# A change to a kernel

A Trainium2 kernel in raw Bass for eight cores. Each change is traced through the code before it is run; then its result is given, and at the end why.

## The inputs

The reference program's inputs, by name, type and shape, before any split over the cores:

~~~text
L0_attn_a_x: float32 [4, 512, 256]
L0_attn_a_qkv_w: float32 [16, 48]
L0_attn_a_conv_w0: float32 [8, 1, 3, 3]
L0_attn_a_conv_b0: float32 [8]
L0_attn_a_conv_w1: float32 [8, 1, 3, 3]
L0_attn_a_conv_b1: float32 [8]
L0_attn_a_proj_w: float32 [16, 16]
L0_attn_a_proj_b: float32 [16]
L0_attn_a_ln_w: float32 [16]
L0_attn_a_ln_b: float32 [16]
L0_attn_b_w_qkv: float32 [768, 256]
L0_attn_b_b_qkv: float32 [768]
L0_ffn_gate_W_packed: int32 [2048, 128]
L0_ffn_gate_scales: float32 [2048, 8]
L0_ffn_up_W_packed: int32 [2048, 128]
L0_ffn_up_scales: float32 [2048, 8]
L0_ffn_down_W_packed: int32 [256, 1024]
L0_ffn_down_scales: float32 [256, 64]
~~~

## The kernel

This version passes the check below. Parts that the changes do not touch are left out, as marked.

~~~python
from contextlib import ExitStack
import numpy as np
import concourse.bass as bass
from concourse import mybir
P = 128
CORES = 8
PAIR = 2
ROWS, D = 512, 256
RT = ROWS // P
OWN = ROWS // PAIR
QT = OWN // P
GRP = 32
OGRP = GRP // PAIR
KT = D // P
CH = 16
HCH = CH // 2
WIN = 8
# ... lines 18 to 23 left out
NH, HD = 16, 16
# ... lines 25 to 28 left out
EPS = 1e-5
# ... lines 30 to 34 left out
MAX_EXP = 8
MQK, MKQ = 2 * P, P // PAIR
# ... lines 37 to 39 left out
C_COS = C_MKQ + MKQ
C_SIN = C_COS + ROWS
C_BOTH = C_SIN + ROWS
# ... lines 43 to 55 left out
constants_set clock_words_set blocks_ready second_blocks_ready conv_bias_ready conv_bias_projected conv_bias_taken
raw_scales_in scale_max_ready scale_max_turned scale_max_spread scale_max_all scale_max_taken
var_ready rstd_ready xn_ready xt_ready xt_evacuated xt_lo_ready
dve_chain pool_chain
# ... lines 60 to 66 stand in the diff
b_qk_projected b_rope_sum b_rope_ready b_hi_ready b_lo_ready b_max_row_in
b_picked b_picked_out b_spilled0 b_spilled1 b_spilled2 b_spilled3 b_stacked0 b_stacked1 b_heads_set
b_v_ready b_v_out b_vhi_ready b_vlo_ready b_qk_ready b_max_taken b_max_scaled b_max_t_ready b_max_hi b_max_lo
b_max_in0 b_max_in1 b_kq_ready b_exp_ready b_phi_ready b_plo_ready b_plo_shared b_av_done
# ... lines 71 to 75 left out
def program(nc, x, x_rows, a_qkv_blocks, a_shifted_blocks, a_proj_blocks, a_taps, a_conv_bias, a_proj_w, a_rows,
            b_qkv_t, b_bias_t, bv_row, ring_rows, head_picks, gate_words, gate_scale_t, up_words,
            up_scale_t, down_words, down_scale_t, consts, scratch, spill, out):
    f32, f16, bf16, i32 = mybir.dt.float32, mybir.dt.float16, mybir.dt.bfloat16, mybir.dt.int32
# ... lines 80 to 82 left out
    AX = mybir.AxisListType
    ctx = ExitStack()
    with ctx:
        def sb(name, shape, dt=f32):
            return ctx.enter_context(nc.sbuf_tensor(name, shape, dt))
# ... lines 88 to 94 left out
        cos_t = con[:, C_COS:C_COS + ROWS]
        sin_t = con[:, C_SIN:C_SIN + ROWS]
        both_parts = con[:, C_BOTH:C_BOTH + OUT]
        masks = sb("masks", [P, P + MQK + MKQ], bf16)
        eye_bf, mask_qk, mask_kq = masks[:, 0:P], masks[:, P:P + MQK], masks[:, P + MQK:P + MQK + MKQ]
# ... lines 100 to 130 left out
        half_neg = sb("half_neg", [P, RT])
        row_memory = sb("row_memory", [P, 4 * RT * D])
        X, xn = (row_memory[:, n * RT * D:(n + 1) * RT * D].rearrange("p (j d) -> p j d", j=RT) for n in range(2))
# ... lines 134 to 145 left out
        def part(shape, dt=f32):
            n = int(np.prod(shape[1:]))
            size = n * mybir.dt.size(dt) // 4
            at = arena_at[0]
            arena_at[0] = at + size
            assert arena_at[0] <= TEMPS_AT + 3 * RT * D
            v = arena[0:shape[0], at:at + size]
            if dt != f32:
                v = v.bitcast(dt)
            names = "abcd"[:len(shape) - 1]
            if len(names) == 1:
                return v
            return v.rearrange(f"p ({' '.join(names)}) -> p {' '.join(names)}",
                               **{k: n for k, n in zip(names, shape[1:])})
# ... lines 160 to 164 left out
            def link(ins):
                count[0] += 1
                ins.then_inc(sem, 1)
                eng.wait_ge(sem, count[0])
            return link
        def ln_gather(dve, link, tiles):
# ... lines 171 to 174 left out
            nc.vector.tensor_scalar(veps[:, here], mv[:, here, 1], EPS, 2.0 ** (-2 * X_EXP), ALU.add, ALU.mult
                                    ).then_inc(s["var_ready"], 1)
        def ln_root(pool, tiles, n=0):
            pool.wait_ge(s["var_ready"], n + 1)
            here = slice(tiles[0], tiles[-1] + 1)
            nc.gpsimd.tensor_tensor(rstd[:, here], veps[:, here], half_neg[:, here], ALU.pow).then_inc(s["rstd_ready"], 1)
        def ln_apply(dve, src, tiles, n=0):
            dve.wait_ge(s["rstd_ready"], n + 1)
            for j in tiles:
                nc.vector.tensor_scalar(xn[:, j, :], src[:, j, :], mv[:, j, 0:1], rstd[:, j:j + 1],
                                        ALU.subtract, ALU.mult).then_inc(s["xn_ready"], 1)
        def keep_clock(o, count):
            for _ in range(count):
                nc.tensor.matmul(o, w_hi[0][:, F - P:F], w_hi[0][:, F - ROWS:F], start=True, stop=True)
# ... lines 189 to 199 left out
        xna = sb("xna", [P, RT, D])
        a_back = xna
        a_stats = sb("a_stats", [P, RT, 6])
        a_mv = sb("a_mv", [P, RT, 2])
        a_veps = sb("a_veps", [P, RT])
        a_rstd = sb("a_rstd", [P, RT])
        score = [sb(f"score{br}", [P, WG, WIN, WIN]) for br in range(2)]
        smx = [sb(f"smx{br}", [P, WG * WIN]) for br in range(2)]
        rsum = [sb(f"rsum{br}", [P, WG, WIN]) for br in range(2)]
# ... lines 209 to 215 stand in the diff
        arena_at[0] = 0
        R = 3
        gl = [part([P, ROWS]) for _ in range(2)]
        inter = [part([P, ROWS]) for _ in range(R)]
        ih = [part([P, ROWS], f16) for _ in range(R)]
        il = [part([P, ROWS], f16) for _ in range(R)]
# ... lines 222 to 224 left out
        prod = [part([P, HCH, WG, WIN * WIN]) for _ in range(2)]
        flat = prod[0].rearrange("p a b c -> p (a b c)")
        att, att2, tok = (flat[:, n * RT * D:(n + 1) * RT * D] for n in range(3))
        codes, scale = zip(*((part([P, F], u8), part([P, F])) for _ in range(3)))
# ... lines 229 to 232 left out
        qkv_rows = part([P, WG, 4, BLK])
        qk_cols = part([P, 2, WG, HCH, WIN])
        v_cols = part([P, WIN, 2, BLK])
        arena_at[0] = TEMPS_AT
        xta = part([P, KT, ROWS])
        xtp = part([P, WIN, HALVES, ROWS // WIN])
        xbr = [part([P, WG, WIN, HCH]) for _ in range(2)]
        arena_at[0] = TEMPS_AT
        brt = part([P, HALVES, ROWS])
# ... lines 242 to 271 left out
        def decode_values(dve, n):
            m, c2 = PIECES[n]
            dve.wait_ge(s["codes_decoded"], n + 1)
            dve.wait_ge(s[f"scales_in{n}"], 16)
            if n >= 2:
                dve.wait_ge(s["weight_lo_ready"], n - 1)
            g = scale[m][:, c2 * PIECE:(c2 + 1) * PIECE].unsqueeze(1).broadcast_to([P, 2, PIECE])
            nc.vector.scalar_tensor_tensor(wf[n % 2][:].rearrange("p (e n) -> p e n", e=2), mag[n % 2][:],
                                           rpow2[:, m:m + 1], g, ALU.mult, ALU.mult
                                           ).then_inc(s["weight_f32_ready"], 1)
# ... lines 282 to 301 left out
        def halve(dve, stage):
            for n in HALVED[stage]:
# ... lines 304 to 306 left out
                nc.vector.tensor_tensor(lower, lower, upper, ALU.add).then_inc(s["a_halved"], 1)
# ... lines 308 to 327 left out
        def add_attention(dve, n):
            dve.wait_ge(s["x_rows_in"], 16)
            dve.wait_ge(s[f"a_back{n}"], 16 * QT)
            for j in range(n * QT, (n + 1) * QT):
                nc.vector.tensor_tensor(X[:, j], X[:, j], a_back[:, j], ALU.add).then_inc(s["x_taken"], 1)
        def prepare():
            with nc.Block() as block:
                @block.sync
                def _(sp):
# ... lines 337 to 342 left out
                    def attn_a(dst, src):
                        sp.dma_start(dst, src).then_inc(s["attn_a_weights_in"], 16)
                    for j in range(RT):
                        sp.dma_start(X[:, j], x[0, j * P:(j + 1) * P]).then_inc(s[f"a_x_in{j}"], 16)
                    sp.dma_start(con[:, 0:C_COS], consts[:, 0:C_COS]).then_inc(s["consts_in"], 16)
# ... lines 348 to 354 left out
                    for m, words in enumerate((gate_words, up_words, down_words)):
                        sp.dma_start(codes[m], words).then_inc(s[f"codes_in{m}"], 16)
                    for n in range(len(PIECES)):
                        load_scale(n)
                    sp.dma_start(con[:, C_COS:], consts[:, C_COS:]).then_inc(s["tables_in"], 16)
                    sp.dma_start(bqk[:].rearrange("p a b c -> p (a b c)"), b_bias_t
                                 ).then_inc(s["attn_b_weights_in"], 16)
                    sp.dma_start(picks[:].rearrange("p n w l m -> p (n w l m)"), head_picks
                                 ).then_inc(s["attn_b_weights_in"], 16)
                    sp.dma_start(bv[:].rearrange("p a b -> p (a b)"), bv_row.unsqueeze(0).broadcast_to([P, NH * HD])
                                 ).then_inc(s["attn_b_weights_in"], 16)
                    sp.wait_ge(s["a_xn_ready"], RT)
                    sp.dma_start(X, x_rows.rearrange("(j p) w -> p j w", p=P)).then_inc(s["x_rows_in"], 16)
                    t4 = tok.rearrange("p (j c w) -> p j c w", j=RT, c=CH)
                    back = scratch.rearrange("c (q w) -> c q w", w=D)
                    for j in range(QT):
                        dst = scratch[:, j * P * CH:(j + 1) * P * CH].rearrange("c (p w) -> p c w", w=CH)
                        sp.wait_ge(s["a_tok_ready"], j + 1)
                        sp.dma_start(dst, t4[:, j]).then_inc(s[f"a_stored{j // QT}"], 16)
                    for o in range(PAIR):
                        sp.wait_ge(s[f"a_stored{o}"], 16 * QT)
                        for t in range(QT):
                            sp.dma_start(a_back[:, QT * o + t],
                                         back[t * CH // QT:(t + 1) * CH // QT, o * OGRP:(o + 1) * OGRP]
                                         ).then_inc(s[f"a_back{o}"], 16)
                    sp.wait_ge(s["x_rows_in"], 16)
                    sp.wait_ge(s["tables_in"], 16)
                    sp.wait_ge(s["attn_b_weights_in"], 16 * 3)
                @block.gpsimd
                def _(pool):
                    nc.gpsimd.memset(half_neg[:], -0.5).then_inc(s["constants_set"], 1)
# ... lines 386 to 388 left out
                    for n in range(2):
                        pool.wait_ge(s["a_var_ready"], n + 1)
                        here = slice(n * QT, (n + 1) * QT)
                        nc.gpsimd.tensor_tensor(a_rstd[:, here], a_veps[:, here], half_neg[:, here], ALU.pow
                                                ).then_inc(s["a_rstd_ready"], 1)
                    pool.wait_ge(s["a_xt_ready"], 1)
                    pool.wait_ge(s["attn_a_weights_in"], 16 * 5)
# ... lines 396 to 407 stand in the diff
                    blocks = a_qkv_blocks.rearrange("p (b w t c) -> p b w t c", b=2, w=3, c=HCH)
                    act.wait_ge(s["a_x_in0"], 16)
                    act.dma_start(shifted[:].rearrange("p a b c -> p (a b c)"), a_shifted_blocks
                                  ).then_inc(s["a_first_weights_in"], 16)
                    act.dma_start(conv[:].rearrange("p a b c -> p (a b c)"),
                                  a_taps.unsqueeze(0).broadcast_to([P, 2 * 3 * HCH])
# ... lines 414 to 451 left out
                    for m in range(2):
                        act.wait_ge(s["a_proj_ready"], m + 1)
                        h = slice(m * RT * D // 2, (m + 1) * RT * D // 2)
                        nc.scalar.activation(att2[:, h], bank(2 + m), ACT.Square).then_inc(s["a_sq_ready"], 1)
                    t4 = tok.rearrange("p (j c w) -> p j c w", j=RT, c=CH)
                    for j in range(QT, RT):
                        act.wait_ge(s["a_tok_ready"], j + 1)
                        act.dma_start(scratch[:, j * P * CH:(j + 1) * P * CH].rearrange("c (p w) -> p c w", w=CH), t4[:, j]
                                      ).then_inc(s[f"a_stored{j // QT}"], 16)
# ... lines 461 to 463 left out
                def _(pe):
# ... lines 465 to 467 left out
                    for j in range(RT):
                        pe.wait_ge(s["a_xn_ready"], j + 1)
# ... lines 470 to 570 left out
                def _(dve):
                    link = chain(dve, s["dve_chain"])
                    nc.vector.memset(w_hi[0][:, F - ROWS:F], 0.0).then_inc(s["clock_words_set"], 1)
                    def taps_of(br, tap):
                        return conv[:, br, tap, :].unsqueeze(1).broadcast_to([P, WIN, HCH])
                    for n in range(2):
                        these = range(n * QT, (n + 1) * QT)
                        for j in these:
                            dve.wait_ge(s[f"a_x_in{j}"], 16)
                            ins = nc.vector.bn_stats(a_stats[:, j, :], X[:, j, :])
                        link(ins)
                        for j in these:
                            ins = nc.vector.bn_aggr(a_mv[:, j, :], a_stats[:, j, :])
                        link(ins)
# ... lines 585 to 590 stand in the diff
                    link(ins)
# ... lines 592 to 603 stand in the diff
                    ins.then_inc(s["second_blocks_ready"], 1)
                    nc.vector.tensor_copy(conv_bias_wide[:], conv_bias[:].broadcast_to([CH, P])
                                          ).then_inc(s["conv_bias_ready"], 1)
                    def scale_max_own():
                        dve.wait_ge(s["scale_max_turned"], 1)
                        link(nc.vector.tensor_reduce(smax_own[:], bank(4)[0:3, 0:P], AX.X, ALU.max))
                        nc.vector.tensor_scalar(smax_diag[:], ident[0:3, 0:3], smax_own[:, 0:1], None, ALU.mult
                                                ).then_inc(s["scale_max_spread"], 1)
                    def take_projected():
                        dve.wait_ge(s["conv_bias_projected"], 1)
                        nc.vector.tensor_tensor(pb_, pb_, bank(5)[:, 0:CH], ALU.add).then_inc(s["conv_bias_taken"], 1)
# ... lines 615 to 617 left out
                    def centre_projection():
                        dve.wait_ge(s["conv_bias_taken"], 1)
                        for rows, w, mean in ((bdp[:], WIN, centre[:]),
                                              (pb_.unsqueeze(1), 1, centre[:, 0:1])):
                            n = rows.shape[0]
                            link(nc.vector.tensor_reduce(mean, rows, AX.X, ALU.add))
                            link(nc.vector.tensor_scalar(mean, mean, -1.0 / CH, None, ALU.mult))
                            link(nc.vector.tensor_tensor(rows, rows, mean.unsqueeze(2).broadcast_to([n, w, CH]), ALU.add))
                        link(nc.vector.tensor_tensor(pb_w[:], pb_, lw, ALU.mult))
                        nc.vector.tensor_tensor(bdp_w[:], bdp[:], lw.unsqueeze(1).broadcast_to([P, WIN, CH]), ALU.mult)
                        for wide_, row in ((pb_wide[:], pb_), (pb_wide_w, pb_w[:])):
                            ins = nc.vector.tensor_copy(wide_.rearrange("p (t c) -> p t c", c=CH),
                                                        row.unsqueeze(1).broadcast_to([P, ROWS // CH, CH]))
                        ins.then_inc(s["pb_wide_ready"], 1)
                    def scale_powers():
                        dve.wait_ge(s["scale_max_taken"], 1)
                        link(nc.vector.tensor_scalar(pow2[:].bitcast(i32), gmax[:].bitcast(i32), 0x7F800000, None,
                                                     ALU.bitwise_and))
                        link(nc.vector.reciprocal(rpow2[:], pow2[:]))
                        link(nc.vector.tensor_scalar(rpow2[:], rpow2[:], 2.0 ** (W_EXP + 14), None, ALU.mult))
                    def softmax(br):
                        s64 = score[br][:].rearrange("p g i j -> p (g i) j")
                        S = bank(br).rearrange("p (w j) -> p w j", j=WIN)
                        dve.wait_ge(s["a_summed"], 4 * (br + 1))
                        link(nc.vector.tensor_reduce(smx[br][:], S, AX.X, ALU.max))
                        nc.vector.tensor_tensor(s64, S, smx[br][:].unsqueeze(2).broadcast_to([P, WG * WIN, WIN]),
                                                ALU.subtract).then_inc(s["a_score_shifted"], 1)
# ... lines 645 to 672 left out
                    link(nc.vector.tensor_copy(masks[:], con[:, C_ID:C_ID + P + MQK + MKQ]))
                    back = 2.0 ** -(X_EXP + W_EXP)
                    link(nc.vector.tensor_scalar(c_ge[:], pow2[:, 0:1], back, None, ALU.mult))
                    link(nc.vector.tensor_scalar(c_in[:], rpow2[:, 0:1], 2.0 ** (I_EXP - X_EXP - 2 * W_EXP - 14), None,
                                                 ALU.mult))
                    link(nc.vector.tensor_tensor(c_dn[:], pow2[:, 0:1], pow2[:, 1:2], ALU.mult))
                    link(nc.vector.tensor_scalar(c_dn[:], c_dn[:], pow2[:, 2:3], 2.0 ** -(W_EXP + I_EXP),
                                                 ALU.mult, ALU.mult))
                    dve.wait_ge(s["attn_b_weights_in"], 16 * 3)
                    link(nc.vector.tensor_scalar(bqk[:], bqk[:], 2.0 ** (X_EXP + WB_EXP), None, ALU.mult))
                    TH = RT * CH // 2
                    full = [P, TH, CH]
                    def half_of(t, m):
                        return t[:, m * RT * D // 2:(m + 1) * RT * D // 2].rearrange("p (t c) -> p t c", c=CH)
# ... lines 687 to 692 left out
                    ins.then_inc(s["a_second_t_out"], 1)
                    decode_values(dve, 0)
                    decode_codes(dve, link, 1)
# ... lines 696 to 710 stand in the diff
                            nc.vector.tensor_tensor(
                                tok.rearrange("p (j c w) -> p j w c", j=RT, c=CH)[:, j],
                                att.rearrange("p (j w c) -> p j w c", j=RT, c=CH)[:, j],
                                xna[:, j, :].rearrange("p (w c) -> p w c", c=CH), ALU.add
                            ).then_inc(s["a_tok_ready"], 1)
                    weight_lo(dve, 0)
                    weight_lo(dve, 1)
                    decode_codes(dve, link, 2)
                    decode_values(dve, 2)
                    weight_lo(dve, 2)
                    add_attention(dve, 0)
            nc.all_engine_barrier(sems_to_clear=stage_signals)
# ... lines 723 to 726 left out
        def feed_forward(last):
            rows = OWN if last else ROWS
            tiles = rows // P
            parts = [range(tiles)] if last else [range(QT), range(QT, RT)]
            G = ROWS // rows
# ... lines 732 to 735 left out
            with nc.Block() as block:
                @block.sync
                def _(sp):
                    if not last:
                        sp.dma_start(wb32, b_qkv_t.rearrange("(k p) w n -> p k (w n)", p=P)
                                     ).then_inc(s["b_weights_f32_in"], 16)
                        sp.wait_ge(s["b_weights_f32_in"], 16)
                    if last:
                        sp.wait_ge(s["f_done"], tiles)
                        sp.dma_start(out.rearrange("(j p) w -> p j w", p=P), xn[:, 0:tiles]
                                     ).then_inc(s["x_out_stored"], 16)
                        sp.wait_ge(s["x_out_stored"], 16)
                @block.gpsimd
                def _(pool):
# ... lines 750 to 752 left out
                def _(act):
# ... lines 754 to 784 left out
                def _(pe):
                    transpose_rows(pe, lambda r, kt: r.rearrange("p (m k) -> p k m", k=KT)[:, kt],
                                   4 if last else 9, parts)
                    def hidden(m, i, o, part=None):
                        cols = slice(0, rows) if part is None else slice(part[0] * P, (part[-1] + 1) * P)
                        for g in range(G):
                            n = 0
                            for w, xx, ready in ((w_hi[m], xh, "xt_evacuated"), (w_lo[m], xh, None),
                                                 (w_hi[m], xl, "xt_lo_ready")):
                                for kt in range(KT):
                                    if i == m == g == 0 and ready:
                                        pe.wait_ge(s[ready], KT * parts.index(part) + kt + 1)
# ... lines 797 to 845 left out
                def _(dve):
# ... lines 847 to 858 left out
                    for n, these in enumerate(parts):
                        cols = slice(these[0] * P, (these[-1] + 1) * P)
                        for kt in range(KT):
                            dve.wait_ge(s["xt_evacuated"], KT * n + kt + 1)
                            nc.vector.tensor_tensor(xl[:, kt, cols], turned_bank(n, kt)[:, cols], xh[:, kt, cols],
                                                    ALU.subtract).then_inc(s["xt_lo_ready"], 1)
                    def inter_lo(i):
# ... lines 866 to 868 left out
                        nc.vector.tensor_tensor(il[i % R], inter[i % R], ih[i % R], ALU.subtract
                                                ).then_inc(s["inter_lo_ready"], 1)
                    for i in range(NST):
                        if not last and i in LATE_AT:
                            decode_codes(dve, link, LATE_AT[i])
                            decode_values(dve, LATE_AT[i])
# ... lines 875 to 878 left out
                        if not last and 0 <= i - 1 - WB_AT < WB_PIECES:
                            n = i - 1 - WB_AT
                            dve.wait_ge(s["wb_hi_ready"], n + 1)
                            nc.vector.scalar_tensor_tensor(wb_piece(wb_parts[1], n), wb_piece(wb32, n), 2.0 ** WB_EXP,
                                                           wb_piece(wb_parts[0], n), ALU.mult, ALU.subtract
# ... lines 884 to 888 left out
                        nc.vector.scalar_tensor_tensor(inter[i % R], gl[i % 2], c_in[:, 0:1],
                                                       up_bank(i), ALU.mult, ALU.mult
                                                       ).then_inc(s["inter_ready"], 1)
                    inter_lo(NST - 1)
                    for j in range(tiles):
                        dve.wait_ge(s["down_finished"], j // per_bank + 1)
                        nc.vector.scalar_tensor_tensor((xn if last else X)[:, j], down_tile(j), c_dn[:, 0:1], X[:, j],
                                                       ALU.mult, ALU.add).then_inc(s["f_done"], 1)
                        if not last and j:
                            dve.wait_ge(s["f_done"], j)
                            nc.vector.bn_stats(stats[:, j - 1, :], X[:, j - 1, :])
                    if not last:
                        dve.wait_ge(s["f_done"], RT)
# ... lines 902 to 909 stand in the diff
        rh = part([P, 4, ROWS], f16)
        rl = part([P, 4, ROWS], f16)
        def turn_bank(t, swap):
# ... lines 913 to 915 left out
        def wide(which):
            return ROWS if which else OWN
# ... lines 918 to 923 left out
        vf = part([P, RT, NH, HD])
        pt = [part([P, STRIPS]) for _ in range(PR)]
        ph = [part([P, STRIPS], f16) for _ in range(PR)]
        pl = [part([P, STRIPS], f16) for _ in range(PR)]
        ot = [row_memory[:, 2 * RT * D + n * ROWS:2 * RT * D + (n + 1) * ROWS] for n in range(2)]
        nmax = sb("nmax", [P, NH * QT])
        mxh = sb("mxh", [2 * QT, 2, 2, P], f16)
        rec = sb("rec", [P, QT, NH // 2])
        osc = sb("osc", [P, QT, NH // 2, HD])
# ... lines 933 to 944 left out
        def out_bank(h):
            return bank(2 + h)[:, 0:QT * NH // 4 * OUT]
        def column_bank():
            return bank(4, 2)
        def attention_b():
# ... lines 950 to 956 stand in the diff
                        rows = slice(HD * first % P, P)
                        for lo, src, ready in ((0, rh, "b_hi_ready"), (1, rl, "b_lo_ready")):
                            sp.wait_ge(s[ready], t + 1)
                            sp.dma_start(spill[which, first:HG * (g + 1), lo, :, 0:wide(which)],
                                         src[rows, t, 0:wide(which)]).then_inc(s[f"b_spilled{t}"], 16)
                    def stack(t):
                        g, which = turn_of(t)
                        heads = slice((PICKED, HG)[g], HG * (g + 1))
                        sp.wait_ge(s[f"b_spilled{t}"], 32)
                        stacked = s[f"b_stacked{g}"]
                        both = spill[which, heads, :, :, 0:wide(which)].rearrange("n l c r -> (l c) n r")
                        dst = (qs, ks)[which]
                        sp.dma_start(dst[0:2 * HD, heads, :], both).then_inc(stacked, 16)
                        if which:
                            sp.dma_start(dst[2 * HD:4 * HD, heads, :], both).then_inc(stacked, 16)
                        else:
                            for c, lo in ((2, 1), (3, 0)):
                                sp.dma_start(dst[HD * c:HD * c + HD, heads, :],
                                             spill[which, heads, lo, :, 0:wide(which)].rearrange("n c r -> c n r")
# ... lines 976 to 980 left out
                    def max_row(q):
                        max_in = s[f"b_max_in{q % 2}"]
                        if q >= 2:
# ... lines 984 to 990 stand in the diff
                    max_row(1)
                    spill_out(3)
                    stack(2)
# ... lines 994 to 997 left out
                def _(pool):
# ... lines 999 to 1003 left out
                    for t in range(4):
                        if t == 2:
                            pool.wait_ge(s["b_vhi_ready"], 1)
                            nc.gpsimd.tensor_tensor(va[:, :, :, HD:2 * HD], vf, va[:, :, :, 0:HD], ALU.subtract
# ... lines 1008 to 1010 left out
                        nc.gpsimd.tensor_tensor(rl[:, t, 0:w], qf[:, t, 0:w], rh[:, t, 0:w], ALU.subtract
                                                ).then_inc(s["b_lo_ready"], 1)
                    for n in range(NH):
# ... lines 1014 to 1016 left out
                        mine = slice(0, STRIPS // 2 if n >= NH - SHARED else STRIPS)
                        nc.gpsimd.tensor_tensor(pl[n % PR][:, mine], pt[n % PR][:, mine], ph[n % PR][:, mine], ALU.subtract
                                                ).then_inc(s["b_plo_ready"], 1)
                @block.scalar
                def _(act):
# ... lines 1022 to 1044 left out
                    def probabilities(n):
# ... lines 1046 to 1048 left out
                        nc.scalar.activation(pt[n % PR], column_bank()[:, 0:STRIPS], ACT.Exp,
                                             scale=float(HD) ** -0.5).then_inc(s["b_exp_ready"], 1)
# ... lines 1051 to 1055 left out
                    def weighted_out(p):
# ... lines 1057 to 1059 left out
                        nc.scalar.copy(ot[p % 2][:, 0:OWN], bank(6 + p % 2)[:, 0:OWN]).then_inc(s["b_o_out"], 1)
# ... lines 1061 to 1077 left out
                def _(pe):
# ... lines 1079 to 1103 left out
                    for k, (which, n) in enumerate(PICK_ORDER):
                        pe.wait_ge(s["b_rope_sum"], 4 if which and n >= 2 else 2)
                        w = wide(which)
                        for m in range(1 if which else 2):
                            for lo, (src, ready) in enumerate(((rh, "b_hi_ready"), (rl, "b_lo_ready"))):
                                pe.wait_ge(s[ready], 1 if which else 2)
                                ins = nc.tensor.matmul(pick_bank(which, n)[0:4 * HD, m * w:(m + 1) * w],
                                                       picks[:, n + m, which, lo, :], src[:, 1 - which, 0:w],
                                                       start=lo == 0, stop=lo == 1)
                        ins.then_inc(s["b_picked"], 1)
                    def row_scores(n):
# ... lines 1115 to 1119 left out
                            pe.wait_ge(s["b_stacked1"], 16 * 5)
                        S = bank(score_base(n), ring)
                        for k, (t, (o, w)) in enumerate(QK_STRIP.items()):
                            if n >= 1 and (n >= LEAD or n % 2 == 0 or n == 3):
# ... lines 1124 to 1130 stand in the diff
                                             ).then_inc(s["b_qk_ready"], 1)
                    def max_turn(q):
                        pe.wait_ge(s["b_max_scaled"], q + 1)
                        if q >= 3:
                            pe.wait_ge(s["b_max_lo"], q)
                        nc.tensor.transpose(max_bank(q)[0:2 * QT, 0:P],
                                            nmax[:, 2 * QT * q:2 * QT * (q + 1)], ident
                                            ).then_inc(s["b_max_t_ready"], 1)
                    def column_scores(n):
                        if n:
                            pe.wait_ge(s["b_exp_ready"], n)
                        S = column_bank()
                        if n in FILLED:
                            keep_clock(S[:, 0:ROWS], FILLED[n])
# ... lines 1145 to 1152 stand in the diff
                        ins.then_inc(s["b_kq_ready"], 1)
                    def values(n):
                        p, r = divmod(n, 2)
# ... lines 1156 to 1162 left out
                        for t in range(RT):
                            o, w = KQ_STRIP[t]
                            for x, part_ in enumerate((ph, pl)):
                                ins = nc.tensor.matmul(bank(6 + p % 2)[OW * r:OW * r + OW, t * MKQ:OWN],
# ... lines 1167 to 1170 left out
                    def turn(p):
                        pe.wait_ge(s["b_o_out"], p + 1)
                        for j in range(QT):
                            o = (j * NH // 4 + p % (NH // 4)) * OUT
                            ins = nc.tensor.matmul(out_bank(p // (NH // 4))[:, o:o + OUT],
# ... lines 1176 to 1181 stand in the diff
                    project(2, (0,))
                    max_turn(0)
# ... lines 1184 to 1190 stand in the diff
                    column_scores(1)
                    max_turn(1)
                    for n in range(steps):
# ... lines 1194 to 1211 left out
                def _(dve):
                    link = chain(dve, s["dve_chain"])
                    ln_gather(dve, link, range(RT))
                    ln_apply(dve, X, range(RT))
                    for kt in range(KT):
                        dve.wait_ge(s["xt_evacuated"], kt + 1)
                        nc.vector.tensor_tensor(in_order(xl[:, kt, :]), by_core(bank(6 + kt)),
                                                in_order(xh[:, kt, :]), ALU.subtract
                                                ).then_inc(s["xt_lo_ready"], 1)
                    def rope(t):
                        g, which = turn_of(t)
                        w = wide(which)
                        for swap, (dst, table) in enumerate(((qf, cos_t), (rsin, sin_t))):
# ... lines 1225 to 1229 left out
                            nc.vector.scalar_tensor_tensor(o, src, bqk[:, which, swap, g:g + 1], tab,
                                                           ALU.add, ALU.mult).then_inc(s["b_rope_sum"], 1)
# ... lines 1232 to 1245 left out
                    def maxima(n):
                        for k, (t, (o, w)) in enumerate(QK_STRIP.items()):
                            dve.wait_ge(s["b_qk_ready"], QT * n + k + 1)
# ... lines 1249 to 1251 left out
                        if n % 2:
                            m = nmax[:, QT * (n - 1):QT * (n + 1)]
                            dve.wait_ge(s["b_max_taken"], QT * (n + 1))
                            nc.vector.tensor_scalar(m, m, 2.0 ** -MAX_EXP, None, ALU.mult
                                                    ).then_inc(s["b_max_scaled"], 1)
                    def max_lo(q):
# ... lines 1258 to 1260 left out
                        nc.vector.tensor_tensor(mxh[:, q % 2, 1, :], max_bank(q)[0:2 * QT, 0:P],
                                                mxh[:, q % 2, 0, :], ALU.subtract).then_inc(s["b_max_lo"], 1)
# ... lines 1263 to 1284 left out
                    for n in range(NH - SHARED, NH):
# ... lines 1286 to 1288 left out
                        nc.vector.tensor_tensor(pl[n % PR][:, mine], pt[n % PR][:, mine], ph[n % PR][:, mine],
                                                ALU.subtract).then_inc(s["b_plo_shared"], 1)
# ... lines 1291 to 1322 left out
def head_picks():
    picks = np.zeros((P, PICKED, 2, 2, 4, HD), np.float16)
    d = np.arange(HD)
    for n in range(PICKED):
        for which, order in enumerate(((0, 1, 1, 0), (0, 1, 0, 1))):
            for c, lo in enumerate(order):
                picks[HD * n + d, n, which, lo, c, d] = 1
    return picks.reshape(P, -1)
def kernel(**inputs):
    import concourse.bacc as bacc
    from concourse.bass_utils import run_bass_kernel_spmd
    given = {n: np.asarray(v) for n, v in inputs.items()}
    a, f = "L0_attn_a_", "L0_ffn_"
    arrays = {"x": np.ascontiguousarray(given[a + "x"])}
    w, pw = given[a + "qkv_w"], given[a + "proj_w"]
    blocks = np.zeros((WIN, CH, 2, 3, WIN, HCH), w.dtype)
    shifted = np.zeros((WIN, CH, 3, WIN, HCH), w.dtype)
    proj = np.zeros((2, WIN, HCH, WIN, CH), pw.dtype)
# ... lines 1341 to 1348 left out
    arrays["a_qkv_blocks"] = columns.reshape(P, -1)
    arrays["a_shifted_blocks"] = shifted.reshape(P, -1)
    arrays["a_proj_blocks"] = proj.reshape(P, -1)
    arrays["a_taps"] = np.stack([given[a + "conv_w0"][:, 0, 1, :].T, given[a + "conv_w1"][:, 0, :, 1].T]).reshape(-1)
    arrays["a_conv_bias"] = np.concatenate([given[a + "conv_b0"], given[a + "conv_b1"]]).reshape(CH, 1)
    arrays["a_proj_w"] = np.ascontiguousarray(pw)
    arrays["a_rows"] = np.concatenate([given[a + n] for n in ("proj_b", "ln_w", "ln_b")])
    w = given["L0_attn_b_w_qkv"].reshape(NH, 3, HD, D).transpose(3, 1, 0, 2).reshape(D, 3, NH * HD)
    bias = given["L0_attn_b_b_qkv"].reshape(2, HG, 3, HD)
    swapped = np.arange(NH * HD).reshape(NH, 2, HD // 2)[:, ::-1].reshape(-1)
    arrays["b_qkv_t"] = np.ascontiguousarray(
        np.stack([w[:, 0], w[:, 0][:, swapped], w[:, 1], w[:, 1][:, swapped], w[:, 2]], 1))
# ... lines 1361 to 1367 stand in the diff
    def by_pair(t, rows):
        return t.T.reshape(NCH // 2, rows, D).swapaxes(0, 1).reshape(rows, F)
    def low_bytes(t):
        t = np.ascontiguousarray(t.reshape(P, QUARTERS, 2, PIECE // 2).swapaxes(2, 3)).reshape(P, F)
        return np.ascontiguousarray(t.view(np.uint8).reshape(P, F, t.dtype.itemsize)[:, :, 0])
    for n in MATRICES:
        w, sc = given[f + n + "_W_packed"], given[f + n + "_scales"]
        w, sc = (by_pair(w, P), by_pair(sc, D // QB)) if n == "down" else (by_chunk(w), by_chunk(sc))
        arrays[n + "_words"], arrays[n + "_scale_t"] = low_bytes(w), np.ascontiguousarray(sc)
    x = arrays.pop("x")
    per_core = []
    for core in range(CORES):
        b, half = divmod(core, PAIR)
        place = (np.arange(GRP) + OGRP * half) % GRP
        grouped = x[b].reshape(CH, GRP, D)[:, place]
        per_core.append({
            "x": np.ascontiguousarray(x[b].reshape(GRP, CH, D)[place]).reshape(1, ROWS, D),
            "x_rows": np.ascontiguousarray(grouped.reshape(CH, PAIR, OGRP, D).transpose(1, 0, 2, 3)).reshape(ROWS, D),
            **arrays,
# ... lines 1387 to 1390 left out
    scratch = nc.dram_tensor("scratch", (CH, ROWS * CH), mybir.dt.float32, kind="Internal").ap()
    spill = nc.dram_tensor("spill", (2, NH, 2, HD, ROWS), mybir.dt.float16, kind="Internal").ap()
    out = nc.dram_tensor("out_dram", (OWN, D), mybir.dt.float32, kind="ExternalOutput").ap()
# ... lines 1394 to 1397 left out
    return np.stack([np.concatenate(own[PAIR * b:PAIR * b + PAIR], 1).reshape(ROWS, D)
                     for b in range(CORES // PAIR)])
~~~

## The check

Each version is built for the chip and then run in the instruction-level simulator with its race detector on. The run must end, and the outputs must be finite and agree with the reference within bounds. A version can fail by a data race, a semaphore race, a deadlock, NaN or inf, wrong values, a read of memory that it has not written, or a refusal by the build. The simulator fills memory that was never written with NaN and refuses most reads of bytes that still belong to an earlier tile. The race detector takes semaphore waits and drains, with what follows from them, as order. Queue order serves between TensorE's matmuls and transposes, except in the row-tile case below; on another engine it does not order a compute instruction's write after an earlier compute instruction's read, whatever the distance. It also counts as data races, when nothing orders them, two engines on one PSUM bank and 32-partition quadrant, reads included; two matmuls from different row tiles of one tiling mode into one bank and quadrant; and two Pool instructions in which different Q7 cores both read or both write the same 16 partitions, the cores being counted from each operand's start partition. A wait on an engine's compute instruction covers its earlier compute instructions. Most reads of SBUF or PSUM bytes last written under another tensor's name are refused, padding included.

## Change 1, to the kernel above

~~~diff
--- before.py
+++ after.py
@@ -60,7 +60,7 @@
 a_x_in0 a_x_in1 a_x_in2 a_x_in3 a_var_ready a_rstd_ready a_xn_ready a_xt_ready a_xt_out a_xt_placed
 a_qkv_ready a_qkv_out a_conv_ready a_v_out a_product a_halved a_summed a_score_shifted a_exp_ready a_prob_ready a_xn_biased
 a_branch_ready a_branch_t_ready a_branch_t_out a_second_t_out pb_wide_ready a_proj_ready a_weighted_ready
-a_sq_ready a_att_var a_att_rstd a_tok_ready a_stored0 a_stored1
+a_sq_ready a_att_var a_tok_ready a_stored0 a_stored1
 gate_ready up_ready gelu_table_asked gelu_ready inter_ready inter_hi_ready inter_lo_ready
 down_used down_finished f_done
 b_weights_f32_in wb_hi_ready wb_lo_ready
@@ -209,7 +209,7 @@
         pb_wide_w = score[1][:].rearrange("p g i j -> p (g i j)")
         pb_w = sb("pb_w", [P, CH])
         centre = sb("centre", [P, WIN])
-        v16, r16 = (sb(name, [P, RT * CH]) for name in ("v16", "r16"))
+        v16, r16, t16 = (sb(name, [P, RT * CH]) for name in ("v16", "r16", "t16"))
         raw_scales = score[0][:].rearrange("p a b c -> p (a b c)")[:, 0:3 * P].rearrange("p (m n) -> p m n", m=3)
         mag = [sb(f"mag{n}", [P, 2, PIECE], f16) for n in range(2)]
         wf = [sb(f"wf{n}", [P, 2 * PIECE]) for n in range(2)]
@@ -396,12 +396,6 @@
                     xt3 = xna[:].rearrange("p j (t c) -> p (j t) c", c=CH)
                     nc.gpsimd.tensor_tensor(xt3, xt3, lb.unsqueeze(1).broadcast_to([P, RT * CH, CH]), ALU.add
                                             ).then_inc(s["a_xn_biased"], 1)
-                    TH = RT * CH // 2
-                    for m in range(2):
-                        h = slice(m * TH, (m + 1) * TH)
-                        pool.wait_ge(s["a_att_var"], m + 1)
-                        nc.gpsimd.tensor_tensor(r16[:, h], v16[:, h], half_neg[:, 0:1].broadcast_to([P, TH]), ALU.pow
-                                                ).then_inc(s["a_att_rstd"], 1)
                 @block.scalar
                 def _(act):
                     scale_a = float(HCH) ** -0.5
@@ -585,6 +579,12 @@
                         here = slice(n * QT, (n + 1) * QT)
                         nc.vector.tensor_scalar(a_veps[:, here], a_mv[:, here, 1], EPS, None, ALU.add
                                                 ).then_inc(s["a_var_ready"], 1)
+                    for j in range(RT):
+                        if j % QT == 0:
+                            dve.wait_ge(s["a_rstd_ready"], j // QT + 1)
+                        nc.vector.tensor_scalar(xna[:, j, :], X[:, j, :], a_mv[:, j, 0:1],
+                                                a_rstd[:, j:j + 1], ALU.subtract, ALU.mult
+                                                ).then_inc(s["a_xn_ready"], 1)
                     dve.wait_ge(s["a_first_weights_in"], 16 * 3)
                     for tap in range(3):
                         ins = nc.vector.tensor_tensor(shifted[:, tap], shifted[:, tap], taps_of(0, tap), ALU.mult)
@@ -592,12 +592,6 @@
                     link(nc.vector.tensor_tensor(bd1[:, 3], shifted[:, 0], shifted[:, 1], ALU.add))
                     nc.vector.tensor_tensor(bd1[:, 3], bd1[:, 3], shifted[:, 2], ALU.add
                                             ).then_inc(s["blocks_ready"], 1)
-                    for j in range(RT):
-                        if j % QT == 0:
-                            dve.wait_ge(s["a_rstd_ready"], j // QT + 1)
-                        nc.vector.tensor_scalar(xna[:, j, :], X[:, j, :], a_mv[:, j, 0:1],
-                                                a_rstd[:, j:j + 1], ALU.subtract, ALU.mult
-                                                ).then_inc(s["a_xn_ready"], 1)
                     dve.wait_ge(s["attn_a_weights_in"], 16 * 5)
                     for tap in range(3):
                         ins = nc.vector.tensor_tensor(bd2[:, 5 - tap], bd2[:, 2], taps_of(1, tap), ALU.mult)
@@ -696,15 +690,19 @@
                     for m in range(2):
                         h = slice(m * TH, (m + 1) * TH)
                         dve.wait_ge(s["a_sq_ready"], m + 1)
-                        link(nc.vector.tensor_reduce(v16[:, h], half_of(att2, m), AX.X, ALU.add))
-                        nc.vector.tensor_scalar(v16[:, h], v16[:, h], 1.0 / CH, EPS, ALU.mult, ALU.add
-                                                ).then_inc(s["a_att_var"], 1)
-                    decode_values(dve, 1)
+                        nc.vector.tensor_reduce(v16[:, h], half_of(att2, m), AX.X, ALU.add).then_inc(s["a_att_var"], 1)
+                    dve.wait_ge(s["a_att_var"], 2)
+                    link(nc.vector.tensor_scalar(v16[:], v16[:], 1.0 / CH, EPS, ALU.mult, ALU.add))
+                    link(nc.vector.tensor_scalar(r16[:].bitcast(i32), v16[:].bitcast(i32), -0.5, float(0x5F3759DF),
+                                                 ALU.mult, ALU.add))
+                    for _ in range(3):
+                        link(nc.vector.scalar_tensor_tensor(t16[:], r16[:], -0.5, r16[:], ALU.mult, ALU.mult))
+                        link(nc.vector.tensor_tensor(t16[:], t16[:], v16[:], ALU.mult))
+                        link(nc.vector.scalar_tensor_tensor(r16[:], t16[:], 1.5, r16[:], ALU.add, ALU.mult))
                     dve.wait_ge(s["a_xn_biased"], 1)
                     for m in range(2):
                         h = slice(m * TH, (m + 1) * TH)
                         dve.wait_ge(s["a_weighted_ready"], m + 1)
-                        dve.wait_ge(s["a_att_rstd"], m + 1)
                         link(nc.vector.tensor_tensor(half_of(att, m), bank(m).rearrange("p (t c) -> p t c", c=CH),
                                                      r16[:, h].unsqueeze(2).broadcast_to(full), ALU.mult))
                         for j in range(m * RT // 2, (m + 1) * RT // 2):
@@ -902,8 +900,8 @@
                         link(nc.vector.bn_stats(stats[:, RT - 1, :], X[:, RT - 1, :]))
             nc.all_engine_barrier(sems_to_clear=stage_signals)
         arena_at[0] = 0
-        qs = part([66, NH, OWN], f16)
-        ks = part([66, NH, ROWS], f16)
+        qs = part([67, NH, OWN], f16)
+        ks = part([67, NH, ROWS], f16)
         va = part([P, RT, NH, OW], f16)
         qf = part([P, 4, ROWS])
         rsin = part([P, 4, ROWS])
@@ -950,7 +948,8 @@
             with nc.Block() as block:
                 @block.sync
                 def _(sp):
-                    sp.dma_start(ks[64:66], ring_rows).then_inc(s["b_max_row_in"], 16)
+                    sp.dma_start(ks[64:67], ring_rows[0:3]).then_inc(s["b_max_row_in"], 16)
+                    sp.dma_start(qs[64:65], ring_rows[3:4, :, 0:OWN]).then_inc(s["b_max_row_in"], 16)
                     def spill_out(t):
                         g, which = turn_of(t)
                         first = (PICKED, HG)[g]
@@ -984,7 +983,7 @@
                             sp.wait_ge(max_in, 32 * (q // 2))
                         for lo in range(2):
                             sp.wait_ge(s["b_max_lo"] if lo else s["b_max_hi"], q + 1)
-                            sp.dma_start(qs[64 + lo:65 + lo, 2 * q:2 * q + 2, :].rearrange(
+                            sp.dma_start(qs[65 + lo:66 + lo, 2 * q:2 * q + 2, :].rearrange(
                                 "o n (t r) -> o (n t) r", r=P), mxh[:, q % 2, lo, :]).then_inc(max_in, 16)
                     max_row(0)
                     spill_out(2)
@@ -1124,7 +1123,7 @@
                                 pe.wait_ge(s["b_max_taken"], QT * (n - 1 if n >= LEAD else n - 2) + k + 1)
                             if o >= 512 and n >= LEAD:
                                 pe.wait_ge(s["b_max_lo"], n // 2)
-                            nc.tensor.matmul(S[:, o:o + w], qs[0:64, n, t * P:(t + 1) * P], ks[0:64, n, 0:w],
+                            nc.tensor.matmul(S[:, o:o + w], qs[0:65, n, t * P:(t + 1) * P], ks[0:65, n, 0:w],
                                              start=True, stop=False, skip_group_check=True)
                             nc.tensor.matmul(S[:, o + w - MQK:o + w], eye_bf, mask_qk,
                                              start=False, stop=True, skip_group_check=True
@@ -1145,8 +1144,8 @@
                         if n % 2 == 0:
                             pe.wait_ge(s[f"b_max_in{n // 2 % 2}"], 32 * (n // 4 + 1))
                         for t, (o, w) in KQ_STRIP.items():
-                            nc.tensor.matmul(S[:, o:o + w], ks[0:66, n, t * P:(t + 1) * P],
-                                             qs[0:66, n, t * MKQ:OWN], start=True, stop=False,
+                            nc.tensor.matmul(S[:, o:o + w], ks[0:67, n, t * P:(t + 1) * P],
+                                             qs[0:67, n, t * MKQ:OWN], start=True, stop=False,
                                              skip_group_check=True)
                             ins = nc.tensor.matmul(S[:, o:o + MKQ], eye_bf, mask_kq,
                                                    start=False, stop=True, skip_group_check=True)
@@ -1176,6 +1175,7 @@
                                                    ot[p % 2][:, j * P:(j + 1) * P], both_parts,
                                                    start=True, stop=True)
                         ins.then_inc(s["b_o_t_ready"], 1)
+                    pe.wait_ge(s["b_max_row_in"], 32)
                     row_scores(0)
                     row_scores(1)
                     pe.wait_ge(s["b_v_out"], 1)
@@ -1184,7 +1184,6 @@
                     project(2, (1,))
                     row_scores(2)
                     row_scores(3)
-                    pe.wait_ge(s["b_max_row_in"], 16)
                     column_scores(0)
                     pe.wait_ge(s["b_rope_sum"], 6)
                     project(3)
@@ -1361,7 +1360,8 @@
     both = np.stack([bias[:, :, 0:2], np.roll(bias[:, :, 0:2], HD // 2, -1)])
     arrays["b_bias_t"] = np.ascontiguousarray(both.transpose(2, 4, 3, 0, 1)).reshape(P, 8)
     arrays["bv_row"] = np.ascontiguousarray(bias[:, :, 2]).reshape(-1)
-    arrays["ring_rows"] = np.full((2, NH, ROWS), 2.0 ** MAX_EXP, np.float16)
+    arrays["ring_rows"] = np.full((4, NH, ROWS), 2.0 ** MAX_EXP, np.float16)
+    arrays["ring_rows"][3] = 0
     arrays["head_picks"] = head_picks()
     def by_chunk(t):
         return t.T.reshape(-1, NCH // 2, P, 2).swapaxes(2, 3).reshape(-1, F)
~~~

### Trace

1. The hunks in order.
 - Semaphore list: `a_att_rstd` leaves.
 - Buffers: `t16` joins `v16, r16`, [128, 64] f32, 256 bytes per partition.
 - Pool in `prepare`: the loop that raised `v16` to -0.5 and incremented `a_att_rstd` leaves, with its wait on `a_att_var`.
 - DVE: the `xna` normalisation loop moves ahead of the `a_first_weights_in` wait and the tap products. Its waits on `a_rstd_ready` go with it.
 - DVE tail of attention A: bit-trick inverse root and three refinements go onto DVE. `decode_values(dve, 1)` and the `a_att_rstd` wait leave.
 - `qs`, `ks`: 66 rows become 67.
 - SP: `ring_rows[0:3]` into `ks[64:67]`, `ring_rows[3:4]` into `qs[64:65]`, both on `b_max_row_in`. The maxima rows go to `qs[65 + lo]`.
 - PE: row scores contract 65 rows, column scores 67. The `b_max_row_in` wait moves ahead of `row_scores(0)` and becomes 32.
 - Host: `ring_rows` has four rows, the last zero.

2. `a_att_rstd`: the printed increment was on Pool and the printed wait on DVE, and both are removed. `a_att_var` was waited on by Pool at 1 and 2. It is now incremented by the two reduces and waited on by DVE at 2. No printed user of the lost name remains. `TH` on Pool was local to the removed loop, and DVE keeps its own `TH = RT * CH // 2`.

3. Moved `xna` loop. For j = 0 it waits `a_rstd_ready` 1, for j = 2 it waits 2. Pool produces these from `a_var_ready` 1 and 2, which DVE increments in the loop just before. Pool's earlier printed work in that stretch is a memset, so no cycle with the weights appears. `a_mv` was linked before use. SP's overwrite of `X` waits for `a_xn_ready` at RT = 4, counted after all four reads. The move is ordered.

4. New root arithmetic. `v16` becomes sum/16 + EPS after both reduces, through a wait at 2, and each following instruction is passed to `link`. The seed is -0.5 times the integer view plus 0x5F3759DF. VectorE computes in fp32 and converts integers, exact only below 2^24 (the Trainium skill's VectorE page), so the seed's bits are rounded by units of up to about 128. Is that harmful? It is a relative error near 1e-5 in a seed already off by some percent, and three Newton steps remove it. The steps are t = (r * -0.5) * r, t = t * v, r = (t + 1.5) * r, which is the correct iteration. `t16` is written before it is read on every trip. The outputs lie in the same elements as the inputs, and all start at partition 0.

5. `decode_values(dve, 1)` removed. The question is who now makes the scaled values of piece 1. The printed DVE sequence after the change is: `decode_values(dve, 0)`, `decode_codes(dve, link, 1)`, the attention tail, `weight_lo(dve, 0)`, `weight_lo(dve, 1)`, `decode_codes(dve, link, 2)`, `decode_values(dve, 2)`, `weight_lo(dve, 2)`. The new lines of the tail contain no such call. Could an unseen line hold it? `decode_values` waits `codes_decoded` at n + 1 = 2, so it belongs after `decode_codes(..., 1)`, and everything from there to `add_attention(dve, 0)` is printed. The other calls, under `LATE_AT` in the feed-forward, come with their own `decode_codes` and lie after the barrier.

6. Counting `weight_f32_ready`: piece 0 brings it to 1. Previously the removed call brought it to 2 ahead of `weight_lo(dve, 1)`. Now the next increment is in `decode_values(dve, 2)`, which stands behind `weight_lo(dve, 1)` on the same in-order queue. `wf[1]` gets no data before that point either: piece 2 writes `wf[2 % 2] = wf[0]`.

7. What `weight_lo(dve, 1)` waits for is in lines left out. Printed parts show the shape: `decode_values` for n >= 2 waits `weight_lo_ready` at n - 1 before reusing `wf`, so `weight_lo(n)` is the consumer of `wf[n % 2]`, subtracting a high half that another engine makes from the f32 piece. That parallels `wb_hi_ready` at n + 1 ahead of the `wb_parts[1]` subtraction. The high half of piece 1 needs `weight_f32_ready` at 2. If those waits are of that form, the chain is: `weight_lo(dve, 1)` waits for the high half of piece 1, that waits for `weight_f32_ready` = 2, and the only source of 2 is `decode_values(dve, 2)`, queued after `weight_lo(dve, 1)`. The cycle holds on every schedule. Were the waits absent, `wf[1]` would be read with no write before it, but that is less consistent with the signal names.

8. `qs`/`ks` rows. `part` sizes by the trailing shape only, so 67 rows cost no extra arena bytes per partition. `ks[64:67]` receives 256 in three rows and `qs[64]` receives zero over OWN columns, both DMAs being first on SP after the stage barrier. Each adds 16, and the wait for 32 means both landed in full. `row_scores` multiplies 0 by 256, adding nothing. `column_scores` sums 0, high and low maxima, each times 256, as before. The extra wait cannot block, since neither DMA depends on PE.

9. Row tiles: 65 contraction rows starting at partition 0 exceed 64, so the matmul spans the array like the mask matmul on 128 rows. The 67-row product replaces a 66-row one. The maxima still wait on `b_max_in` in multiples of 32. The space growth from `t16` is small.

10. Weighing: attention B's new rows and the root arithmetic close. The riskiest place is the dropped piece-1 decode, whose signal cannot reach 2 before an instruction that transitively needs it. It is met in `prepare`, before attention B. The forecast is a deadlock there, with a read of unwritten `wf[1]` as the weaker alternative should the unseen waits be lax.

Verdict before the run: it deadlocks (chance of passing: 4 in 100).

### Result

The version deadlocked.

~~~text
DeadlockException: Deadlock detected!
simulate(): machine quiescent with 8 timeline(s) still parked — deadlock:
  Core 0: ACT waits for DVE, DVE waits for ACT.
  Core 0: ACT is stuck at I-163 (Activation, kernel.py:292): weight_f32_ready (Sem215) is 1 and must be >= 2. DVE I-692 (TensorScalarPtr, kernel.py:279) would add 1, but comes 8 instructions after I-678, where DVE is stuck; 9 more instructions would add to it.
  Core 0: DVE is stuck at I-678 (TensorTensor, kernel.py:295): weight_hi_ready (Sem216) is 1 and must be >= 2. ACT I-163 (Activation, kernel.py:292) would add 1, but ACT is stuck at it; 10 more instructions would add to it.
  Core 0: SP is stuck at I-711 (EventSemaphore): barrier_Pool_Activation_PE_DVE_SP_release (Sem97) is 0 and must be >= 1. PL I-714 (EventSemaphore, just before kernel.py:720) would add 4, but comes 1 instruction after I-713, where PL is stuck; 7 more instructions would add to it.
  Core 0: PL is stuck at I-713 (EventSemaphore, just after kernel.py:397): barrier_Pool_Activation_PE_DVE_SP_gather (Sem96) is 2 and must be >= 4. ACT I-704 (Drain, just after kernel.py:292) would add 1, but comes 3 instructions after I-163, where ACT is stuck; 29 more instructions would add to it.
  Core 0: PE is stuck at I-707 (EventSemaphore, just after kernel.py:559): barrier_Pool_Activation_PE_DVE_SP_release (Sem97) is 0 and must be >= 1. PL I-714 (EventSemaphore, just before 
~~~

## Trying a fix

Steps 5 to 7 found this: ACT I-163 needs `weight_f32_ready` 2, DVE I-678 needs `weight_hi_ready` 2. DVE I-692 is likely the call for piece 2. The removed `decode_values(dve, 1)` must stand before `weight_lo(dve, 1)`; after the Newton loop keeps its old slot before the `a_xn_biased` wait.

~~~diff
--- before.py
+++ after.py
@@ -700,4 +700,5 @@
                         link(nc.vector.tensor_tensor(t16[:], t16[:], v16[:], ALU.mult))
                         link(nc.vector.scalar_tensor_tensor(r16[:], t16[:], 1.5, r16[:], ALU.add, ALU.mult))
+                    decode_values(dve, 1)
                     dve.wait_ge(s["a_xn_biased"], 1)
                     for m in range(2):
~~~

Piece 1 raises `weight_f32_ready` to 2 before `weight_lo(dve, 1)`, so ACT can make the high half and the cycle opens. `codes_decoded` 2 comes from the earlier `decode_codes(dve, link, 1)`, and `wf[1]` is filled before its readers. No buffer or semaphore is added. The run never reached attention B, so a fault in the 65-row or 67-row products or in the new root's values could still show. Both were traced as sound, which leaves a modest risk. Chance of passing: 90 in 100.

The patched version passed the check.

The run confirms that the restored call opens the cycle, and that the rest of the change passes with it; the patched version was not run on a chip. The patch cures the fault: piece 1 is computed again, not merely counted. It takes back one deletion, so DVE again does this product ahead of the tail's weighting and token sums. By the message, which shows DVE past those sums with `weight_f32_ready` at 1, the call could also stand after them, just before `weight_lo(dve, 0)`.

## Why change 1 failed

The deciding rule is in the code and the message: a wait is met only by increments that do not themselves depend on that wait having passed. Before the change, `decode_values(dve, 1)` stood ahead of the `a_xn_biased` wait on the same in-order queue, so piece 1 was written and counted before DVE asked for its high half. A chip would hang too; the Trainium skill's page on hangs names an unsatisfiable set of semaphore waits as a usual cause.

The trace in hindsight. The forecast was right. Steps 5 to 7 decided it. Step 7 rested on left-out lines for the waits of `weight_lo` and of the ScalarE activation; the message confirms both. The patched version keeps the moved `xna` loop, the DVE inverse root and the 67-row operands, and passes, which settles for the simulator that they do no harm together; none of them was run alone.

To carry over. When a change removes or moves a producer call in a pipeline of numbered pieces, count the increments of its semaphore that remain ahead of each consumer on the same in-order queue, and follow the wait through the other engine back to that queue.
